# A change to a kernel

A Trainium2 kernel in raw Bass. Each change is traced through the code before it is run; then its result is given, and at the end why.

## The inputs

The reference program's inputs, by name, type and shape:

~~~text
x: float32 [32, 112, 512]
ctx_2048: float32 [32, 375, 512]
mask_BxS2_bf1: bool [32, 375]
L0_xattn_Wq: float32 [512, 512]
L0_xattn_Wk: float32 [512, 512]
L0_xattn_Wv: float32 [512, 512]
L0_xattn_Wo: float32 [512, 512]
L0_xattn_ln_gamma: float32 [512]
L0_xattn_ln_beta: float32 [512]
L0_xattn_gate: float32 [1]
~~~

## The kernel

This version passes the check below. Parts that the changes do not touch are left out, as marked.

~~~python
from contextlib import ExitStack
import concourse.bass as bass
from concourse import mybir
F32 = mybir.dt.float32
F32R = mybir.dt.float32r
U8 = mybir.dt.uint8
ALU = mybir.AluOpType
ACT = mybir.ActivationFunctionType
AX = mybir.AxisListType
B, T, S, D = 32, 112, 375, 512
HEADS, HD = 16, 32
KT = D // 128
HC = 128 // HD
ST, SP_ = 3, 125
SE = S + 1
GB = 4
GROUPS = B // GB
GN = GB * T
SLOTS = B * KT
TILES = B * T // 128
RING = 256
PAIRS = SLOTS // 2
HT = HC * T
BLK = HT // 32
NB = 6
VB = 3
XB = 4
QB = 3
SCALE = float(HD) ** -0.5
EPS = 1e-5
LOWEST = -3e38
WARM_UP = 9
PASSES = ((0, 0), (0, 1), (1, 0))
def xattn(nc, xT, x, ctx, ctxT, mask, wqT, wkT, wvT, woT, gamma, beta, gate, out, row_max):
    es = ExitStack()
    with es:
        def sb(name, shape, dt=F32):
            return es.enter_context(nc.sbuf_tensor(name, shape, dt))
        def sem(name):
            return es.enter_context(nc.semaphore(name))
        w_kvo = [sb(f"w_{w}", [128, 2, KT, D], F32R) for w in "kvo"]
        wk, wv, wo = w_kvo
        WN = KT * D
        QN = KT * T
        STAGED = 2 * GB * QN
        shared_q = sb("shared_q", [128, STAGED + QB * QN + 4 * WN])
# ... lines 47 to 53 left out
        q_kept = nc.dram_tensor("q_kept", (GROUPS, 128, GB * QN), F32, kind="Internal").ap()
        XR = 4 * KT * GN + 9 * 128
        shared_r = sb("shared_r", [128, XR], F32R)
        behind_r = nc.sbuf_base
        def cut_r(at, *shape):
            n = 1
            for k in shape:
                n *= k
            names = "abcd"[:len(shape)]
            ap = shared_r[:, at:at + n].rearrange(
                f"p ({' '.join(names)}) -> p {' '.join(names)}", **dict(zip(names, shape)))
            return at + n, ap
        at, xr = cut_r(0, 2, 2, KT, GN)
        at, cT = cut_r(0, 2, 2, KT, SE)
        at, oT = cut_r(at, 2, KT, RING)
# ... lines 69 to 75 left out
        place, at = {}, 0
# ... lines 77 to 82 left out
        XRAW = 2 * WN
        def cut_f(name):
            return shared_f[:, place[name]:place[name] + sizes[name]]
        xraw = shared_f[:, XRAW:XRAW + 2 * KT * GN].rearrange("p (g c n) -> p g c n", g=2, c=KT)
        MASK = XRAW + 2 * KT * GN
# ... lines 88 to 90 left out
        pv = cut_f("pv")
# ... lines 92 to 123 left out
        part_kept = nc.dram_tensor("part_kept", (32, HC, HT // 8), F32, kind="Internal").ap()
        share_kept = nc.dram_tensor("share_kept", (64, 32), F32, kind="Internal").ap()
        psum_all = es.enter_context(nc.psum_tensor("banks", [128, 8, 512], F32))
        bank = [psum_all[:, i, :] for i in range(8)]
        KB, VO = 6, 7
        SUMMED = B - 3
# ... lines 130 to 178 left out
        rstd_done = sem("rstd_done")
# ... lines 180 to 183 left out
        k_done = sem("k_done")
        v_mm = sem("v_mm")
        v_done = sem("v_done")
        s_mm = sem("s_mm")
        s_row = sem("s_row")
        s_out = sem("s_out")
# ... lines 190 to 195 left out
        exp_done = sem("exp_done")
        sum_half = sem("sum_half")
        sum_done = sem("sum_done")
        pv_mm = sem("pv_mm")
        pv_out = sem("pv_out")
        dsum_done = sem("dsum_done")
        rden_done = sem("rden_done")
        rspread_done = sem("rspread_done")
        o_norm = sem("o_norm")
        part_done = sem("part_done")
# ... lines 206 to 212 left out
        o_hi = sem("o_hi")
        o_done = sem("o_done")
        y_mm = sem("y_mm")
        xb_done = sem("xb_done")
# ... lines 217 to 227 left out
        wT = {"k": wkT, "v": wvT, "o": woT}
        def need(engine, s, value):
            if value > 0:
                engine.wait_ge(s, value)
        def q_bank(g, m):
            return bank[KT + (m + 2) % KT] if g else bank[m]
        def score_place(n, j):
            r = 3 * (n % 2) + j
            if r < 2:
                return (0, 1, 2, 3), (r, r, r, r)
            if r < 4:
                return (0, 1, 4, 5), (r, r, r - 2, r - 2)
            return (2, 3, 4, 5), (r - 2, r - 2, r - 2, r - 2)
        def score_view(n, j):
            banks, places = score_place(n, j)
            at = [512 * b + T * q for b, q in zip(banks, places)]
            whole = psum_all[0:SP_, 0, 0:T]
            return bass.AP(tensor=whole.tensor, offset=at[0],
                           ap=[whole.ap[0], [at[2] - at[0], 2], [512, 2], [1, T]])
        def whole(b):
            return 0 <= b < B - 1
        def pair(m):
            return 0 <= m < PAIRS
        def last_half(i):
            return pv[:, (B - 1) % 2 * HT + 2 * T * i:(B - 1) % 2 * HT + 2 * T * (i + 1)]
        def last_pair(i):
            return last_half(i).rearrange("p (c t) -> p c t", c=2)
        def pair_of(a, i):
            at = (B - 1) * T % RING
            return oT[:, a, 2 * i:2 * i + 2, at:at + T]
        x_rows = x.rearrange("b t d -> (b t) d")
        out_rows = out.rearrange("b t d -> (b t) d")
        def tile_of(b):
            return b - 1 - b // 8 if 0 <= b < B and b % 8 else None
        def tiles(b):
            return b - b // 8 if b > 0 else 0
        def pieces(b):
            at = b * T % RING
            n = min(T, RING - at)
            return [(0, at, n)] + ([(n, 0, T - n)] if n < T else [])
        def sums_of(b):
            return pv[:, b % 2 * HT:b % 2 * HT + HT].rearrange("p (c t) -> p c t", c=KT)
        def load_ctx(queue, m):
            need(queue, c_done, m - 2 * KT + 1)
            queue.dma_start(cn[:, m % (2 * KT), :], ctxT_v[m // KT, :, m % KT, :]) \
                .then_inc(ld_ctx[m % (2 * KT)], 16)
        def load_rows(queue, c):
            need(queue, stats_done, c)
            for part in (slice(0, 120), slice(120, SP_)):
                queue.dma_start(rows[part, :, :], rows_v[c, part, :, :]).then_inc(ld_rows, 16)
        @block.sync
        def _(sync):
            def load_xT(n):
                g = n % 2
                sync.dma_start(xraw[:, g, :, :], xT_v[:, :, n * GN:n * GN + GN]) \
                    .then_inc(ld_xT[g], 16)
            def load_w(w, dst):
                sync.dma_start(dst, wT[w].rearrange("(c p) n -> p c n", p=128)).then_inc(ld_w[w], 16)
            def load_x(t):
                need(sync, stored[t % XB], t // XB * 16)
                sync.dma_start(xy[:, t % XB, :], x_rows[128 * t:128 * t + 128, :]) \
                    .then_inc(ld_x[t % XB], 16)
            def store(t):
                sync.wait_ge(y_done, t + 1)
                sync.dma_start(out_rows[128 * t:128 * t + 128, :], xy[:, t % XB, :]) \
                    .then_inc(stored[t % XB], 16)
            def keep_q(n):
                sync.wait_ge(q_out, n * KT + KT)
                sync.dma_start(q_kept[n, :, :], staged[:, n % 2, :, :, :]
                               .rearrange("p b c t -> p (b c t)")).then_inc(kept[n % 2], 16)
            def load_q(c):
                if c < GB:
                    sync.wait_ge(kept[0], 16)
                if c >= QB:
                    sync.wait_ge(s_mm, 2 * (c - QB) + 2)
                sync.dma_start(qT[:, c % QB, :, :].rearrange("p c t -> p (c t)"),
                               q_kept[c // GB, :, c % GB * QN:c % GB * QN + QN]) \
                    .then_inc(ld_q[c % QB], 16)
# ... lines 306 to 343 left out
            def store_maxima(p):
                q = p % 2
                if p > 1:
                    sync.wait_ge(ld_max[q], p // 2 * 16)
                sync.wait_ge(quad_max, p + 1)
                sync.dma_start(bass.AP(
                    tensor=row_max.tensor, offset=q * 32 * HC * ST * BLK,
                    ap=[[ST * BLK, HC], [HC * ST * BLK, 32], [1, ST * BLK]]), rmax[:, q, :]) \
                    .then_inc(max_stored[q], 16)
            def load_maxima(p):
                q = p % 2
                sync.wait_ge(max_stored[q], p // 2 * 16 + 16)
                if p > 1:
                    sync.wait_ge(top_done, p - 1)
                sync.dma_start(x4[q][:, :], bass.AP(
                    tensor=row_max.tensor, offset=q * 32 * HC * ST * BLK,
                    ap=[[0, HC], [HC * ST * BLK, 32], [1, HC * ST * BLK]])).then_inc(ld_max[q], 16)
            def store_parts(b):
                need(sync, ld_parts, 16 * b)
                sync.wait_ge(part_done, b * KT + KT)
                sync.dma_start(bass.AP(tensor=part_kept.tensor, offset=0,
                                       ap=[[HT // 8, HC], [HC * HT // 8, 32], [1, HT // 8]]),
                               parts[:, :]).then_inc(parts_stored, 16)
            def load_parts(b):
                sync.wait_ge(parts_stored, 16 * b + 16)
                need(sync, whole_done, b)
                sync.dma_start(part4[:, :], part_kept.rearrange("a q k -> a (q k)")) \
                    .then_inc(ld_parts, 16)
            def store_shares(b):
                need(sync, ld_shares, 64 * b)
                sync.wait_ge(share_done, b + 1)
                sync.dma_start(share_kept.rearrange("(i r) a -> r i a", i=2),
                               share_rows[:, :].rearrange("r (i a) -> r i a", i=2)) \
                    .then_inc(shares_stored, 16)
            def load_shares(b):
                sync.wait_ge(shares_stored, 16 * b + 16)
                need(sync, o_norm, b)
                for h in range(HC):
                    sync.dma_start(rshare[HD * h:HD * h + HD, :].rearrange("p (u t) -> p u t", u=KT),
                                   bass.AP(tensor=share_kept.tensor, offset=T * h,
                                           ap=[[0, HD], [HT, KT], [1, T]])) \
                        .then_inc(ld_shares, 16)
            def summed(b):
                return 0 <= b < SUMMED
            for m in range(PAIRS):
                c, odd = divmod(m, 2)
                if summed(c - 2):
                    if odd:
                        store_shares(c - 2)
                    else:
                        store_parts(c - 2)
                store_maxima(2 * m)
# ... lines 396 to 398 left out
                if summed(c - 2):
                    if odd:
                        load_shares(c - 2)
                    else:
                        load_parts(c - 2)
                for n in (2 * m + 8, 2 * m + 9):
                    if n < SLOTS:
                        load_ctx(sync, n)
                if odd and c + 3 < B:
                    load_rows(sync, c + 3)
                if not odd:
                    if tile_of(c - 4) is not None:
                        store(tile_of(c - 4))
                    if QB <= c + 2 < B:
                        load_q(c + 2)
                if odd and tile_of(c) is not None and tile_of(c) >= XB:
                    load_x(tile_of(c))
            for t in range(tiles(B - 5), TILES):
# ... lines 417 to 420 left out
        def _(pool):
# ... lines 422 to 429 left out
            def mask_bias():
                pool.wait_ge(mask_out, 1)
                pool.tensor_scalar(maskT[0:SP_, :, :], maskT[0:SP_, :, :], -1.0, 3e38,
                                   ALU.add, ALU.mult).then_inc(mask_step, 1)
                pool.wait_ge(mask_step, 1)
                pool.tensor_scalar(maskT[0:SP_, :, :], maskT[0:SP_, :, :], 3e38, None, ALU.mult) \
                    .then_inc(mask_step, 1)
                pool.wait_ge(mask_step, 2)
            STEPS = 5
            steps = [0]
            def then(ins):
                ins.then_inc(ln_step, 1)
                steps[0] = steps[0] + 1
                pool.wait_ge(ln_step, steps[0])
            def row_statistics(c):
                P = SP_
# ... lines 446 to 452 left out
                if c > 1:
                    pool.wait_ge(s_out, (c - 1) * KT * ST)
                    pool.wait_ge(v_done, (c - 1) * ST)
                pool.tensor_tensor(rstd[:P, c % 2, :], tmp[:P, :], rs0[:P, :], ALU.mult) \
                    .then_inc(rstd_done, 1)
            def products(dst, raw, factor, s_step, s_ready):
                for k in range(KT):
                    to = dst if k == 0 else part
                    if k > 1:
                        pool.wait_ge(s_step, 2 * k - 1)
                    pool.tensor_scalar(to[:, :], raw[:, k, :], factor[:, k:k + 1], None, ALU.mult) \
                        .then_inc(s_step, 1)
                    if k > 0:
                        pool.wait_ge(s_step, 2 * k)
                        pool.tensor_tensor(dst[:, :], dst[:, :], part[:, :], ALU.add) \
                            .then_inc(s_step if k < KT - 1 else s_ready, 1)
            def context_lo(m):
                p, k = m // KT % 2, m % KT
                pool.wait_ge(c_hi, m + 1 - KT)
                pool.tensor_tensor(cT[:, p, 1, k, 0:S], cn[:, m % (2 * KT), :],
                                   cT[:, p, 0, k, 0:S].bitcast(F32), ALU.subtract) \
                    .then_inc(c_done, 1)
            def add_bias(t):
                pool.wait_ge(ld_x[t % XB], (t // XB + 1) * 16)
                pool.tensor_tensor(xy[:, t % XB, :], xy[:, t % XB, :], gbo[:, :], ALU.add) \
                    .then_inc(xb_done, 1)
            def result(t):
                pool.wait_ge(xb_done, t + 1)
                pool.wait_ge(y_out, t + 1)
                pool.tensor_tensor(xy[:, t % XB, :], xy[:, t % XB, :], gated[:, :], ALU.add) \
                    .then_inc(y_done, 1)
            def normalised(b):
                o = pv[:, b % 2 * HT:b % 2 * HT + HT]
                if b < SUMMED:
                    pool.wait_ge(ld_shares, 64 * b + 64)
                    pool.wait_ge(pv_out, b * KT + KT)
                    pool.tensor_tensor(o, o, rshare[:, :], ALU.mult).then_inc(o_norm, 1)
                else:
                    pool.wait_ge(rspread_done, b - SUMMED + 1)
                    pool.tensor_tensor(o, o, rspread[:, :], ALU.mult).then_inc(o_norm, 1)
            def low_half(b):
                pool.wait_ge(o_hi, b + 1)
                for t, at, n in pieces(b):
                    last = pool.tensor_tensor(oT[:, 1, :, at:at + n], sums_of(b)[:, :, t:t + n],
                                              oT[:, 0, :, at:at + n].bitcast(F32), ALU.subtract)
                last.then_inc(o_done, 1)
            def sum_chunks(p):
                q, h = p % NB, p % 2
                pool.wait_ge(exp_done, p * ST + 2)
                if p - 2 < SUMMED * KT:
                    need(pool, part_done, p - 1)
                else:
                    pool.wait_ge(pv_mm, p - 1)
                pool.tensor_tensor(psum[0:SP_, h, :], prob[0:SP_, q, 0, :], prob[0:SP_, q, 1, :],
                                   ALU.add).then_inc(sum_half, 1)
                pool.wait_ge(sum_half, p + 1)
                pool.wait_ge(exp_done, p * ST + 3)
                pool.tensor_tensor(psum[0:SP_, h, :], psum[0:SP_, h, :], prob[0:SP_, q, 2, :],
                                   ALU.add).then_inc(sum_done, 1)
            def slot_pair(m):
                c, odd = divmod(m, 2)
                if m == 0:
                    mask_bias()
                if pair(m - 2):
                    sum_chunks(2 * m - 4)
                    sum_chunks(2 * m - 3)
                if not odd and m >= 0:
                    if c > 2:
                        normalised(c - 3)
# ... lines 522 to 524 left out
                    if m == PAIRS - 2:
                        normalised(B - 3)
                    if c + 1 < B and c > 0:
                        row_statistics(c + 1)
                if odd and tile_of(c - 3) is not None:
                    result(tile_of(c - 3))
                if m == PAIRS - 2:
# ... lines 532 to 551 left out
            for w in "kvo":
                pool.wait_ge(w_done[w], KT)
            for q in range(NB):
                pool.memset(prob[96:128, q, :, :], LOWEST).then_inc(low_done, 1)
            pool.wait_ge(q_out, GROUPS * KT)
            for q in range(2):
                pool.memset(psum[96:128, q, :], 0.0).then_inc(low_done, 1)
            pool.wait_ge(low_done, NB + 2)
            pool.wait_ge(c_done, KT)
            for m in range(-1, PAIRS):
# ... lines 562 to 573 left out
        def _(act):
            def load_x0(k):
                act.dma_start(xraw[:, 0, k, :], xT_v[:, k, 0:GN]).then_inc(ld_x0[k], 16)
            load_x0(0)
            act.wait_ge(ident_step, 2)
            act.activation(tmp[:, :], half[:, :], ACT.Copy)
            for k in range(1, KT):
                load_x0(k)
            for k in range(KT):
                act.wait_ge(ld_wq[k], 16)
                act.activation(wq[:, 0, k, :], raw_q[:, k, :], ACT.Copy).then_inc(wq_hi, 1)
            act.wait_ge(ld_const, 48)
            act.activation(gat[:, :], gat[:, :], ACT.Tanh).then_inc(gate_done, 1)
            def q_group(n):
                if n > 1:
                    act.wait_ge(kept[n % 2], n // 2 * 16)
                for m in range(KT):
                    act.wait_ge(q_mm, n * KT + m + 1)
                    act.activation(staged[:, n % 2, :, m, :], q_bank(n % 2, m)[:, 0:GN]
                                   .rearrange("p (b t) -> p b t", t=T), ACT.Copy).then_inc(q_out, 1)
            def context_hi(m):
                c, k = divmod(m, KT)
                act.wait_ge(ld_ctx[m % (2 * KT)], (m // (2 * KT) + 1) * 16)
                if k == 0 and c > 1:
                    act.wait_ge(k_mm, (c - 1) * KT)
                    act.wait_ge(v_mm, (c - 1) * ST)
                act.activation(cT[:, c % 2, 0, k, 0:S], cn[:, m % (2 * KT), :], ACT.Copy) \
                    .then_inc(c_hi, 1)
            def weight_hi(w, raw, dst):
                for k in range(KT):
                    if w == "o":
                        act.wait_ge(ld_w[w], 16)
                    else:
                        act.wait_ge(centred[w], k + 1)
                    act.activation(dst[:, 0, k, :], raw[:, k, :], ACT.Copy).then_inc(w_hi[w], 1)
            q_group(0)
            q_group(1)
            weight_hi("o", raw_o, wo)
            weight_hi("k", raw_k, wk)
            q_group(2)
            weight_hi("v", raw_v, wv)
            q_group(3)
            act.wait_ge(bv_mm, 1)
            act.activation(bv[:, :], bv_bank, ACT.Copy, scale=float(D)).then_inc(bv_out, 1)
            q_group(4)
            q_group(5)
            act.wait_ge(bo_mm, 1)
            act.activation(gbo[:, :], bo_bank, ACT.Copy, scale=gat[:, 0:1]) \
                .then_inc(bo_out, 1)
            q_group(6)
            q_group(7)
            def scores_out(n):
                c, u = divmod(n, KT)
                act.wait_ge(s_mm, n // 2 + 1)
                if u == 0:
                    act.wait_ge(rstd_done, c + 1)
                if n == 0:
                    act.wait_ge(mask_step, 2)
                if n < NB:
                    act.wait_ge(low_done, n + 1)
                for j in range(ST):
                    act.activation(prob[0:SP_, n % NB, j, :]
                                   .rearrange("p (a h t) -> p a h t", a=2, h=2),
                                   score_view(n, j), ACT.Identity,
                                   bias=maskT[0:SP_, j, c:c + 1],
                                   scale=rstd[0:SP_, c % 2, j:j + 1]).then_inc(s_out, 1)
            def exponential(n):
                for j in range(ST):
                    act.wait_ge(sub_done, n * ST + j + 1)
                    act.activation(prob[0:SP_, n % NB, j, :], prob[0:SP_, n % NB, j, :],
                                   ACT.Exp, scale=SCALE).then_inc(exp_done, 1)
            def k_out(n):
                act.wait_ge(k_mm, n + 1)
                act.activation(kT[:, n % 2, :], bank[KB][:, 0:SE], ACT.Copy).then_inc(k_done, 1)
            def v_out(c, j, b=VO):
                act.wait_ge(v_mm, c * ST + j + 1)
                if j == 0:
                    act.wait_ge(rstd_done, c + 1)
                act.activation(v_sb[0:SP_, c % VB, j, :], bank[b][0:SP_, :], ACT.Copy,
                               scale=rstd[0:SP_, c % 2, j:j + 1]).then_inc(v_done, 1)
            def high_half(b):
                act.wait_ge(o_norm, b + 1)
                need(act, y_mm, (b * T - RING + T - 1) // 128 + 1)
                for t, at, n in pieces(b):
                    last = act.activation(oT[:, 0, :, at:at + n], sums_of(b)[:, :, t:t + n], ACT.Copy)
                last.then_inc(o_hi, 1)
            def gated_out(t, at=VO):
                act.wait_ge(y_mm, t + 1)
                need(act, y_done, t)
                act.activation(gated[:, :], bank[at], ACT.Copy, scale=gat[:, 0:1]) \
                    .then_inc(y_out, 1)
            def last_high(i):
                act.wait_ge(last_norm, i + 1)
                act.activation(pair_of(0, i), last_pair(i), ACT.Copy).then_inc(last_hi, 1)
            def weighted_out(p, b=KB):
                act.wait_ge(pv_mm, p + 2)
                if p == (B - 2) * KT:
                    act.wait_ge(dsum_done, 1)
                if p % KT == 0 and p > KT:
                    act.wait_ge(o_done, p // KT - 1)
                if p < SUMMED * KT:
                    act.wait_ge(sum_done, p + 2)
                    at = p % 8 * T
                    act.activation(pv[:, at:at + 2 * T], bank[b][:, 0:2 * T], ACT.Copy) \
                        .then_inc(pv_out, 2)
                    return
                to_pv = place["pv"] + p % 8 * T
                step = place["den"] + p % 4 * T - to_pv
                dst = shared_f[:, to_pv:to_pv + 2 * step] \
                    .rearrange("p (a n) -> p a n", a=2)[:, :, 0:2 * T]
                act.activation(dst, bank[b][:, 0:4 * T].rearrange("p (a n) -> p a n", a=2),
                               ACT.Copy).then_inc(pv_out, 2)
            def first_out(m):
                c, odd = divmod(m, 2)
                if not odd:
                    v_out(c, 0)
                elif c < B - 1:
                    v_out(c, 2)
                else:
                    gated_out(tile_of(c - 3))
            def second_out(m):
                c, odd = divmod(m, 2)
                if not odd:
                    v_out(c, 1)
                if odd and c < B - 1 and tile_of(c - 3) is not None:
                    gated_out(tile_of(c - 3))
            def slot_pair(m):
                c, odd = divmod(m, 2)
                if pair(m - 2):
                    exponential(2 * m - 3)
                if pair(m):
                    second_out(m)
                if pair(m - 3):
                    weighted_out(2 * m - 6)
                if pair(m):
                    scores_out(2 * m)
                if pair(m):
                    scores_out(2 * m + 1)
                if pair(m + 1):
                    k_out(2 * m + 2)
                if not odd and c > 2:
                    high_half(c - 3)
                if pair(m + 1):
                    first_out(m + 1)
                if m == PAIRS - 2:
                    high_half(B - 3)
                if m == -1:
                    act.wait_ge(mask_mm, 1)
                    act.activation(maskT[0:SP_, :, :],
                                   bank[3][0:SP_, 0:ST * B].rearrange("p (j b) -> p j b", j=ST),
                                   ACT.Copy).then_inc(mask_out, 1)
                for n in (2 * m + 6, 2 * m + 7):
                    if n < SLOTS:
                        context_hi(n)
                if pair(m + 1):
                    k_out(2 * m + 3)
                if pair(m - 1) and m < PAIRS - 1:
                    exponential(2 * m - 2)
            for m in range(-1, PAIRS):
                slot_pair(m)
            v_out(B - 1, 2)
            exponential(SLOTS - 4)
            weighted_out(SLOTS - 6)
            gated_out(TILES - 3, 1)
            high_half(B - 2)
            exponential(SLOTS - 3)
            exponential(SLOTS - 2)
            exponential(SLOTS - 1)
            gated_out(TILES - 2)
            last_high(0)
            last_high(1)
        @block.vector
        def _(dve):
            def split(src, hi, lo, s_hi, count, s_done):
                dve.tensor_copy(hi, src).then_inc(s_hi, 1)
                dve.wait_ge(s_hi, count)
                dve.tensor_tensor(lo, src, hi.bitcast(F32), ALU.subtract).then_inc(s_done, 1)
            for k in range(KT):
# ... lines 752 to 757 left out
                dve.tensor_tensor(xr[:, 0, 1, k, :], xraw[:, 0, k, :],
                                  xr[:, 0, 0, k, :].bitcast(F32), ALU.subtract) \
                    .then_inc(x0_done if k < KT - 1 else xr_done, 1)
            def x_group(n):
                i, g = divmod(n, 2)
                dve.wait_ge(ld_xT[g], (i + g) * 16)
                if n > 1:
                    dve.wait_ge(q_mm, (n - 1) * KT)
                split(xraw[:, g, :, :], xr[:, g, 0, :, :], xr[:, g, 1, :, :], xr_hi, n, xr_done)
            def statistics(c):
                dve.wait_ge(ld_rows, (c + 1) * 32)
                need(dve, rstd_done, c - 1)
                need(dve, stats_done, c)
                for j in range(ST):
                    dve.bn_stats(stats[0:SP_, j, :], rows[0:SP_, j, :]).then_inc(bn_step, 1)
                dve.wait_ge(bn_step, (c + 1) * ST)
                for j in range(ST):
                    last = dve.bn_aggr(mv[0:SP_, c % 2, j, :], stats[0:SP_, j, :])
                last.then_inc(stats_done, 1)
            def weight_lo(w, raw, dst):
                for k in range(KT):
                    dve.wait_ge(w_hi[w], k + 1)
                    dve.tensor_tensor(dst[:, 1, k, :], raw[:, k, :], dst[:, 0, k, :].bitcast(F32),
                                      ALU.subtract).then_inc(w_done[w], 1)
            def scaled_sum(w, raw, dst):
                dve.wait_ge(ld_w[w], 16)
                dve.tensor_scalar(dst[:, :], raw[:, 0, :], gam[:, 0:1], None, ALU.mult) \
                    .then_inc(sum_ready[w], 1)
                for k in range(1, KT):
                    dve.wait_ge(sum_ready[w], k)
                    dve.scalar_tensor_tensor(dst[:, :], raw[:, k, :], gam[:, k:k + 1], dst[:, :],
                                             ALU.mult, ALU.add).then_inc(sum_ready[w], 1)
            def centre(w, raw):
                dve.wait_ge(mean_mm[w], 1)
                if w == "v":
                    dve.wait_ge(b_ready, 1)
                for k in range(KT):
                    dve.scalar_tensor_tensor(raw[:, k, :], raw[:, k, :], gam[:, k:k + 1],
                                             mean_bank[w], ALU.mult, ALU.subtract) \
                        .then_inc(centred[w], 1)
# ... lines 798 to 822 left out
            def maxima_of(p):
                return bank[KB if p == SLOTS - 4 else 4 + p % 2][:, 0:HT]
            def join_maxima(p):
                dve.wait_ge(ld_max[p % 2], (p // 2 + 1) * 16)
                dve.tensor_reduce(top[:, p % 2, :], x4[p % 2][:, :].rearrange("p (a k) -> p k a", k=BLK),
                                  AX.X, ALU.max).then_inc(top_done, 1)
            def spread_maximum(p):
                dve.wait_ge(top_done, p + 1)
                dve.transpose(maxima_of(p).rearrange("p (k a) -> p k a", a=32),
                              top[:, p % 2, :].unsqueeze(2).to_broadcast([128, BLK, 32])) \
                    .then_inc(spread_done, 1)
            def quadrant_maxima(n):
                need(dve, max_stored[n % 2], n // 2 * 16)
                for j in range(ST):
                    dve.wait_ge(s_out, n * ST + j + 1)
                    last = dve.tensor_reduce(
                        rmax[:, n % 2, BLK * j:BLK * j + BLK],
                        prob[:, n % NB, j, :].rearrange("p (k a) -> p k a", a=32),
                        AX.X, ALU.max, apply_transpose=True)
                last.then_inc(quad_max, 1)
            def subtract_maximum(p):
                dve.wait_ge(spread_done, p + 1)
                for j in range(ST):
                    dve.tensor_tensor(prob[0:SP_, p % NB, j, :], prob[0:SP_, p % NB, j, :],
                                      maxima_of(p)[0:SP_, :], ALU.subtract).then_inc(sub_done, 1)
            def partial_sums(p):
                dve.wait_ge(sum_done, p + 1)
                if p % KT == 0:
                    need(dve, parts_stored, p // KT * 16)
                u = p % KT
                dve.tensor_reduce(parts[:, BLK * u:BLK * u + BLK],
                                  psum[:, p % 2, :].rearrange("p (k a) -> p k a", a=32),
                                  AX.X, ALU.add, apply_transpose=True).then_inc(part_done, 1)
            def shares(b):
                dve.wait_ge(ld_parts, 16 * b + 16)
                n = KT * BLK
                dve.tensor_reduce(whole_sum[:, 0:n], part4[:, :].rearrange("p (q k) -> p k q", q=HC),
                                  AX.X, ALU.add).then_inc(whole_done, 1)
                dve.wait_ge(whole_done, b + 1)
                dve.reciprocal(whole_sum[:, 0:n], whole_sum[:, 0:n]).then_inc(share_step, 1)
                dve.wait_ge(share_step, b + 2)
                need(dve, shares_stored, 16 * b)
                dve.transpose(share_rows[:, :], whole_sum[:, :]).then_inc(share_done, 1)
            def normalise(b):
                dve.wait_ge(pv_out, b * KT + KT)
                dve.tensor_reduce(dsum[:, :], den.rearrange("p (k a) -> p k a", a=32), AX.X, ALU.max,
                                  apply_transpose=True).then_inc(dsum_done, 1)
                dve.wait_ge(dsum_done, b - SUMMED + 1)
                dve.reciprocal(rden[:, :], dsum[:, :]).then_inc(rden_done, 1)
                dve.wait_ge(rden_done, b - SUMMED + 1)
                need(dve, o_norm, b)
                dve.transpose(rspread[:, :].rearrange("p (k a) -> p k a", a=32),
                              rden[:, :].unsqueeze(2).to_broadcast([128, BLK, 32])) \
                    .then_inc(rspread_done, 1)
            def half_divide(i):
                lo, hi = i * BLK // 2, (i + 1) * BLK // 2
                dve.wait_ge(pv_mm, SLOTS - 2 + 2 * i)
                dve.tensor_reduce(dsum[:, lo:hi], half_den[i][:, 0:2 * T]
                                  .rearrange("p (k a) -> p k a", a=32), AX.X, ALU.max,
# ... lines 882 to 885 left out
                if i == 0:
                    dve.wait_ge(o_norm, B - 1)
                    dve.wait_ge(o_done, B - 1)
                dve.transpose(rspread[:, 32 * lo:32 * hi].rearrange("p (k a) -> p k a", a=32),
                              rden[:, lo:hi].unsqueeze(2).to_broadcast([128, hi - lo, 32])) \
# ... lines 891 to 894 left out
            def last_low(i):
                dve.wait_ge(last_hi, i + 1)
                dve.tensor_tensor(pair_of(1, i), last_pair(i), pair_of(0, i).bitcast(F32),
                                  ALU.subtract).then_inc(last_done[i], 1)
            def last_result():
                dve.wait_ge(xb_done, TILES)
                dve.wait_ge(y_mm, TILES)
                dve.wait_ge(y_done, TILES - 1)
                y = xy[:, (TILES - 1) % XB, :]
                dve.scalar_tensor_tensor(y, bank[1], gat[:, 0:1], y, ALU.mult, ALU.add) \
                    .then_inc(y_done, 1)
            def slot_pair(m):
                c, odd = divmod(m, 2)
                if odd and c + 2 < B and c + 2 > 2:
                    statistics(c + 2)
                if m == 0:
                    statistics(2)
                if m == PAIRS - 2:
                    normalise(B - 3)
                if odd and 0 <= c - 2 < SUMMED:
                    shares(c - 2)
                if pair(m - 1):
                    join_maxima(2 * m - 2)
                    join_maxima(2 * m - 1)
                quadrant_maxima(2 * m)
                quadrant_maxima(2 * m + 1)
                if pair(m - 1):
                    spread_maximum(2 * m - 2)
                    spread_maximum(2 * m - 1)
                    subtract_maximum(2 * m - 2)
                    subtract_maximum(2 * m - 1)
                for p in (2 * m - 4, 2 * m - 3):
                    if 0 <= p < SUMMED * KT:
                        partial_sums(p)
            for m in range(PAIRS - 1):
                slot_pair(m)
            join_maxima(SLOTS - 4)
            dve.wait_ge(pv_out, SLOTS - 6)
            spread_maximum(SLOTS - 4)
            subtract_maximum(SLOTS - 4)
# ... lines 935 to 952 left out
        def _(pe):
            def product(dst, pairs, start=True, stop=True):
                for k, (l, m) in enumerate(pairs):
                    last = pe.matmul(dst, l, m, start=(start and k == 0),
                                     stop=(stop and k == len(pairs) - 1))
                return last
            def q_group(n):
                pe.wait_ge(xr_done, n + 1)
                for m in range(KT):
                    if n > 1:
                        pe.wait_ge(q_out, (n - 2) * KT + m + 1)
                    if n == 2 and m == 3:
                        pe.wait_ge(centred["k"], KT)
                    if n == 4 and m == 3:
                        pe.wait_ge(bv_out, 1)
                    if n == 3 and m == 3:
                        pe.wait_ge(centred["v"], KT)
                    if n == 6 and m == 3:
                        pe.wait_ge(bo_out, 1)
                    for k in range(KT):
                        for e, (a, c) in enumerate(PASSES):
                            last = q_pass(n % 2, k, m, a, c, e)
                    last.then_inc(q_mm, 1)
            def q_pass(g, k, m, a, c, e):
                return pe.matmul(q_bank(g, m)[:, 0:GN],
                                 wq[:, a, k, 128 * m:128 * m + 128], xr[:, g, c, k, :],
                                 start=(k == 0 and e == 0),
                                 stop=(k == KT - 1 and e == len(PASSES) - 1))
            def mean(w, total, behind_q):
                pe.wait_ge(sum_ready[w], KT)
                pe.wait_ge(q_out, behind_q)
                pe.matmul(mean_bank[w], mean_w[:, :], total[:, :], start=True, stop=True) \
                    .then_inc(mean_mm[w], 1)
            def beta_through_v():
                pe.wait_ge(b_ready, 1)
                pe.wait_ge(q_out, 3 * KT)
                for m in range(KT):
                    last = pe.matmul(bv_bank[:, m:m + 1], sum_b[:, 128 * m:128 * m + 128],
                                     ones[:, 0:1], start=True, stop=True)
                last.then_inc(bv_mm, 1)
            def beta_through_o():
                pe.wait_ge(bo_ready, 1)
                pe.wait_ge(q_out, 5 * KT)
                pe.matmul(bo_bank, mean_w[:, :], gated[:, :], start=True, stop=True) \
                    .then_inc(bo_mm, 1)
            def first_q_group():
                for k in range(KT):
                    for e, (a, c) in enumerate(((0, 0), (1, 0), (0, 1))):
                        if e == 0:
                            pe.wait_ge(x0_hi, k + 1)
                            pe.wait_ge(wq_hi, k + 1)
                        elif e == 1:
                            pe.wait_ge(wq_done, k + 1)
                        elif k < KT - 1:
                            pe.wait_ge(x0_done, k + 1)
                        else:
                            pe.wait_ge(xr_done, 1)
                        for m in range(KT):
                            last = q_pass(0, k, m, a, c, e)
                            if k == KT - 1 and e == len(PASSES) - 1:
                                last.then_inc(q_mm, 1)
            pe.wait_ge(ident_done, 3)
            for _ in range(WARM_UP):
                pe.matmul(bank[7][:, 0:128], ident[:, :], ident[:, :], start=True, stop=True)
            first_q_group()
            q_group(1)
            mean("k", sum_k, KT)
            q_group(2)
            mean("v", sum_v, 2 * KT)
            q_group(3)
            beta_through_v()
            q_group(4)
            q_group(5)
            beta_through_o()
            for n in range(6, GROUPS):
                q_group(n)
            def project_k(n):
                c, u = divmod(n, KT)
                if u == 0:
                    pe.wait_ge(c_done, (c + 1) * KT)
                    pe.wait_ge(pad_done, c % 2 + 1)
                    if n == 0:
                        for w in "kvo":
                            pe.wait_ge(w_done[w], KT)
                if n % 2:
                    pe.wait_ge(k_done, n)
                else:
                    need(pe, k_done, n)
                    need(pe, pv_out, n - 6)
                product(bank[KB][:, 0:SE],
                        [(wk[:, a, k, 128 * u:128 * u + 128], cT[:, c % 2, d, k, :])
                         for k in range(KT) for a, d in PASSES]).then_inc(k_mm, 1)
            def project_v(c, j):
                if c == 0 and j == 0:
                    pe.wait_ge(q_out, GROUPS * KT)
                if j == 0:
                    need(pe, y_out, tiles(c - 4))
                need(pe, v_done, c * ST + j)
                product(bank[VO][0:SP_, :],
                        [(cT[:, c % 2, d, k, SP_ * j:SP_ * j + SP_], wv[:, a, k, :])
                         for k in range(KT) for a, d in PASSES]).then_inc(v_mm, 1)
            def output(b, behind_v, at=VO):
                pe.wait_ge(o_done, b + 1)
                pe.wait_ge(v_done, behind_v)
                at_row = 128 * tile_of(b) % RING
                product(bank[at],
                        [(oT[:, a, k, at_row:at_row + 128], wo[:, d, k, :])
                         for k in range(KT) for a, d in PASSES]).then_inc(y_mm, 1)
            def last_output():
                pe.wait_ge(y_out, TILES - 2)
                for i in range(2):
                    pe.wait_ge(last_hi, i + 1)
                    for a, d in ((0, 0), (0, 1), (1, 0)):
                        if a == 1:
                            pe.wait_ge(last_done[i], 1)
                        for k in (2 * i, 2 * i + 1):
                            last = pe.matmul(bank[1], oT[:, a, k, RING - 128:RING], wo[:, d, k, :],
                                             start=(k + a + d == 0), stop=(k == KT - 1 and a == 1))
                last.then_inc(y_mm, 1)
            def scores(n):
                c, u = divmod(n, KT)
                pe.wait_ge(k_done, n + 1)
                if u == 0:
                    pe.wait_ge(ld_q[c % QB], (c // QB + 1) * 16)
                if n % 2 == 0:
                    need(pe, s_out, n * ST)
                for j in range(ST):
                    banks, places = score_place(n, j)
                    if n % 2 == 0 and j == 2:
                        need(pe, sub_done, (n - 2) * ST)
                    if n % 2 and j == 1:
                        pe.wait_ge(s_row, n // 2 + 1)
                    for h in range(HC):
                        part = slice(HD * h, HD * h + HD)
                        last = pe.matmul(bank[banks[h]][0:SP_, T * places[h]:T * places[h] + T],
                                         kT[part, n % 2, SP_ * j:SP_ * j + SP_],
                                         qT[part, c % QB, u, :], start=True, stop=True)
                    if n % 2 == 0 and j == 1:
                        last.then_inc(s_row, 1)
                if n % 2:
                    last.then_inc(s_mm, 1)
            def weighted(p, j, dst):
                c, u = divmod(p, KT)
                for h in range(HC):
                    col = HD * (HC * u + h)
                    last = pe.matmul(dst[HD * h:HD * h + HD, :], v_sb[0:SP_, c % VB, j, col:col + HD],
                                     prob[0:SP_, p % NB, j, T * h:T * h + T],
                                     start=(j == 0), stop=(j == ST - 1))
                return last
            def denominator(term, dst, start, stop):
                for h in range(HC):
                    last = pe.matmul(dst[HD * h:HD * h + HD, :], ones[0:SP_, :],
                                     term[0:SP_, T * h:T * h + T], start=start, stop=stop)
                return last
            def weighted_sums(p, to):
                pe.wait_ge(v_done, (p // KT + 1) * ST)
                pe.wait_ge(exp_done, (p + 2) * ST)
                for q in range(2):
                    for j in range(ST):
                        last = weighted(p + q, j, to[:, q * T:q * T + T])
                if p < SUMMED * KT:
                    last.then_inc(pv_mm, 2)
                    return
                for q in range(2):
                    pe.wait_ge(sum_done, p + q + 1)
                    denominator(psum[:, q, :], to[:, (2 + q) * T:(3 + q) * T], True, True) \
                        .then_inc(pv_mm, 1)
            def last_weighted_sums(p):
                q, i = p % 2, p % KT // 2
                at = slice(q * T, q * T + T)
                for j in range(ST):
                    pe.wait_ge(exp_done, p * ST + j + 1)
                    weighted(p, j, half_bank[i][:, at])
                    last = denominator(prob[:, p % NB, j, :], half_den[i][:, at],
                                       j == 0, j == ST - 1)
                last.then_inc(pv_mm, 1)
            def transpose_mask():
                pe.wait_ge(mask_f_done, 1)
                for j in range(ST):
                    last = pe.transpose(bank[3][0:SP_, B * j:B * j + B],
                                        mask_f[0:B, SP_ * j:SP_ * j + SP_], ident[0:B, 0:B])
                last.then_inc(mask_mm, 1)
            def slot_pair(m):
                c, odd = divmod(m, 2)
                project_k(2 * m)
                if not odd:
                    project_v(c, 0)
                elif c < B - 1:
                    project_v(c, 2)
                else:
                    output(c - 3, c * ST + 2)
                if m == 0:
                    transpose_mask()
                project_k(2 * m + 1)
                if not odd:
                    project_v(c, 1)
                if odd and c < B - 1 and tile_of(c - 3) is not None:
                    output(c - 3, c * ST + ST)
                if pair(m - 3):
                    pe.wait_ge(k_done, 2 * m + 2)
                    weighted_sums(2 * m - 6, bank[KB])
                if m == 0:
                    pe.wait_ge(mask_out, 1)
                scores(2 * m)
                scores(2 * m + 1)
            pe.wait_ge(q_out, (GROUPS - 1) * KT + 2)
            for m in range(PAIRS):
                slot_pair(m)
            pe.wait_ge(y_out, TILES - 3)
            project_v(B - 1, 2)
            pe.wait_ge(sub_done, (SLOTS - 3) * ST)
            weighted_sums(SLOTS - 6, bank[KB])
            pe.wait_ge(s_out, SLOTS * ST)
            output(B - 3, B * ST - 1, 1)
            pe.wait_ge(v_done, B * ST)
            last_weighted_sums(SLOTS - 4)
            last_weighted_sums(SLOTS - 3)
            output(B - 2, B * ST)
            pe.wait_ge(pv_out, SLOTS - KT)
            last_weighted_sums(SLOTS - 2)
            last_weighted_sums(SLOTS - 1)
            last_output()
def kernel(x, ctx_2048, mask_BxS2_bf1, L0_xattn_Wq, L0_xattn_Wk, L0_xattn_Wv, L0_xattn_Wo,
           L0_xattn_ln_gamma, L0_xattn_ln_beta, L0_xattn_gate):
    import numpy as np
    import concourse.bacc as bacc
    from concourse.bass_utils import run_bass_kernel_spmd
    x = np.ascontiguousarray(x)
    arrays = {
        "in_xT": np.ascontiguousarray(x.reshape(B * T, D).T),
        "in_x": x,
        "in_ctx": np.ascontiguousarray(ctx_2048),
        "in_ctxT": np.ascontiguousarray(np.asarray(ctx_2048).transpose(0, 2, 1)),
        "in_mask": np.ascontiguousarray(mask_BxS2_bf1).view(np.uint8),
        "in_wqT": np.ascontiguousarray(np.asarray(L0_xattn_Wq).T),
        "in_wkT": np.ascontiguousarray(np.asarray(L0_xattn_Wk).T),
        "in_wvT": np.ascontiguousarray(np.asarray(L0_xattn_Wv).T),
        "in_woT": np.ascontiguousarray(np.asarray(L0_xattn_Wo).T),
        "in_gamma": np.ascontiguousarray(np.asarray(L0_xattn_ln_gamma).reshape(KT, 128).T),
        "in_beta": np.ascontiguousarray(np.asarray(L0_xattn_ln_beta).reshape(KT, 128).T),
        "in_gate": np.ascontiguousarray(L0_xattn_gate),
    }
    nc = bacc.Bacc("TRN2", target_bir_lowering=False, num_devices=1)
    args = [nc.dram_tensor(n, a.shape, mybir.dt.from_np(a.dtype), kind="ExternalInput").ap()
            for n, a in arrays.items()]
    out = nc.dram_tensor("out", (B, T, D), F32, kind="ExternalOutput").ap()
    row_stats = nc.dram_tensor("row_stats", (B, 2 * S), F32, kind="Internal").ap()
    xattn(nc, *args, out, row_stats)
    return run_bass_kernel_spmd(nc, [arrays], core_ids=[0]).results[0]["out"]
~~~

## The check

Each version is built for the chip and then run in the instruction-level simulator with its race detector on. The run must end, and the outputs must be finite and agree with the reference within bounds. A version can fail by a data race, a semaphore race, a deadlock, NaN or inf, wrong values, a read of memory that it has not written, or a refusal by the build. The simulator fills memory that was never written with NaN and refuses most reads of bytes that still belong to an earlier tile.

## Change 1, to the kernel above

~~~diff
--- before.py
+++ after.py
@@ -665,18 +665,18 @@
             def last_high(i):
                 act.wait_ge(last_norm, i + 1)
                 act.activation(pair_of(0, i), last_pair(i), ACT.Copy).then_inc(last_hi, 1)
+            def batch_out(b):
+                act.wait_ge(pv_mm, b * KT + KT)
+                act.wait_ge(sum_done, b * KT + 2)
+                need(act, o_done, b - 1)
+                act.activation(pv[:, b % 2 * HT:b % 2 * HT + HT], bank[KB][:, 0:HT], ACT.Copy) \
+                    .then_inc(pv_out, KT)
             def weighted_out(p, b=KB):
                 act.wait_ge(pv_mm, p + 2)
                 if p == (B - 2) * KT:
                     act.wait_ge(dsum_done, 1)
                 if p % KT == 0 and p > KT:
                     act.wait_ge(o_done, p // KT - 1)
-                if p < SUMMED * KT:
-                    act.wait_ge(sum_done, p + 2)
-                    at = p % 8 * T
-                    act.activation(pv[:, at:at + 2 * T], bank[b][:, 0:2 * T], ACT.Copy) \
-                        .then_inc(pv_out, 2)
-                    return
                 to_pv = place["pv"] + p % 8 * T
                 step = place["den"] + p % 4 * T - to_pv
                 dst = shared_f[:, to_pv:to_pv + 2 * step] \
@@ -703,7 +703,9 @@
                     exponential(2 * m - 3)
                 if pair(m):
                     second_out(m)
-                if pair(m - 3):
+                if odd and 0 < c <= SUMMED:
+                    batch_out(c - 1)
+                if 2 * m - 6 >= SUMMED * KT:
                     weighted_out(2 * m - 6)
                 if pair(m):
                     scores_out(2 * m)
@@ -1026,6 +1028,10 @@
             beta_through_o()
             for n in range(6, GROUPS):
                 q_group(n)
+            def evicted(n):
+                if n - 6 > SUMMED * KT:
+                    return n - 6
+                return (n // KT - 1) * KT if n % KT == 0 else (n // KT - 1) * KT
             def project_k(n):
                 c, u = divmod(n, KT)
                 if u == 0:
@@ -1034,11 +1040,9 @@
                     if n == 0:
                         for w in "kvo":
                             pe.wait_ge(w_done[w], KT)
-                if n % 2:
-                    pe.wait_ge(k_done, n)
-                else:
-                    need(pe, k_done, n)
-                    need(pe, pv_out, n - 6)
+                need(pe, k_done, n)
+                if n % 2 == 0:
+                    need(pe, pv_out, evicted(n))
                 product(bank[KB][:, 0:SE],
                         [(wk[:, a, k, 128 * u:128 * u + 128], cT[:, c % 2, d, k, :])
                          for k in range(KT) for a, d in PASSES]).then_inc(k_mm, 1)
@@ -1104,15 +1108,19 @@
                     last = pe.matmul(dst[HD * h:HD * h + HD, :], ones[0:SP_, :],
                                      term[0:SP_, T * h:T * h + T], start=start, stop=stop)
                 return last
+            def weighted_batch(b):
+                pe.wait_ge(v_done, b * ST + ST)
+                for p in range(b * KT, b * KT + KT):
+                    pe.wait_ge(exp_done, p * ST + ST)
+                    for j in range(ST):
+                        last = weighted(p, j, bank[KB][:, p % KT * T:p % KT * T + T])
+                last.then_inc(pv_mm, KT)
             def weighted_sums(p, to):
                 pe.wait_ge(v_done, (p // KT + 1) * ST)
                 pe.wait_ge(exp_done, (p + 2) * ST)
                 for q in range(2):
                     for j in range(ST):
                         last = weighted(p + q, j, to[:, q * T:q * T + T])
-                if p < SUMMED * KT:
-                    last.then_inc(pv_mm, 2)
-                    return
                 for q in range(2):
                     pe.wait_ge(sum_done, p + q + 1)
                     denominator(psum[:, q, :], to[:, (2 + q) * T:(3 + q) * T], True, True) \
@@ -1148,7 +1156,10 @@
                     project_v(c, 1)
                 if odd and c < B - 1 and tile_of(c - 3) is not None:
                     output(c - 3, c * ST + ST)
-                if pair(m - 3):
+                if odd and 0 < c <= SUMMED:
+                    pe.wait_ge(k_done, 2 * m + 2)
+                    weighted_batch(c - 1)
+                if 2 * m - 6 >= SUMMED * KT:
                     pe.wait_ge(k_done, 2 * m + 2)
                     weighted_sums(2 * m - 6, bank[KB])
                 if m == 0:
~~~

### Trace

**1. The hunks.**
- ACT: `batch_out(b)` is new. It waits on `pv_mm`, `sum_done` and `o_done`, reads `bank[KB][:, 0:HT]`, writes one half of `pv`, and adds KT = 4 to `pv_out`.
- ACT: `weighted_out` loses its branch for `p < SUMMED * KT`, including `act.wait_ge(sum_done, p + 2)`.
- ACT `slot_pair`: `batch_out(c - 1)` runs at odd m; `weighted_out` runs only from p = 116.
- PE: `evicted(n)` is new, and `project_k` waits `pv_out` for it.
- PE: `weighted_batch(b)` is new; `weighted_sums` loses its early return.
- PE `slot_pair`: the matching calls.

**2. Constants and trips.** B = 32, so SUMMED = 29, SLOTS = 128, PAIRS = 64, HT = 448. Batch b runs at c = b + 1 odd, so m = 2b + 3: b = 0 at m = 3, b = 28 at m = 59. `weighted_sums` then runs at m = 61, 62, 63 for p = 116, 118, 120. No p is skipped or repeated. `pv_out` is 116 after batch 28, then 118, 120, 122, as the later waits count.

**3. Does bank KB stay safe between keys and sums?** Batch b writes KB after `pe.wait_ge(k_done, 2 * m + 2)`, so both key products of the slot have been copied out. The next writer is `project_k(4b + 8)`, with `evicted` = (b + 2 - 1)·4 = 4b + 4, exactly the value after `batch_out(b)`. For b = 28 that is n = 120, which waits 116. n = 122: 116 > 116 is false, so 116, correct. n = 124 waits 118, n = 126 waits 120. The odd n writes behind `k_done` n, and no sum lies between it and the even n. Closed by `need(pe, pv_out, evicted(n))`.

**4. Are the accumulation groups legal?** Columns p%4·112 to +112 end at 448, inside 512 fp32 words. By the Trainium skill on PSUM, `first_mm` clears bits, not data, over the bank and the written quadrants. Each head's three-j group in one quadrant is interleaved with the other heads' groups, which lie in other quadrants (`dst[HD * h:HD * h + HD, :]`). The next p starts only after the previous p's j = 2. No open group shares bank and quadrant with another.

**5. Can the tighter `exp_done` wait hang?** PE at m = 2b + 3 waits `exp_done` up to (4b + 4)·3 before `scores(4b + 6)`. ACT runs `exponential(2 * m - 3)` = 4b + 3 at the top of that slot. It needs `sub_done` from DVE slot 2b + 2, whose `quadrant_maxima(4b + 4)` and (4b + 5) need scores of PE slot 2b + 2. All of that is earlier than the wait. The chain does not come back to the batch; no cycle here.

**6. Is the `pv` half free?** `batch_out(b)` writes half b % 2, last held by b - 2. `need(act, o_done, b - 1)` says batches 0 to b - 2 have had `low_half`, the last reader. Pool reads the new sums behind `pool.wait_ge(pv_out, b * KT + KT)`. The order holds.

**7. Which waits went with the removed branch?** `act.wait_ge(sum_done, p + 2)` did more than its place suggests: ACT later overwrites `prob`, which Pool's `sum_chunks` reads. `prob` has NB = 6 slots, so `scores_out(n)` overwrites the data of n - 6. In slot m, ACT writes n = 2m and 2m + 1 over p = 2m - 6 and 2m - 5; the old wait in that same slot was `sum_done` 2m - 4, covering both. Does the new wait cover every slot?

**8. Odd slot m = 2b + 3.** ACT overwrites p = 4b and 4b + 1. `act.wait_ge(sum_done, b * KT + 2)` is 4b + 2, so both chunk sums have finished. Covered.

**9. Even slot m = 2b + 4.** ACT overwrites p = 4b + 2 and 4b + 3 through `scores_out(4b + 8)` and (4b + 9). No `batch_out` runs at even m, and the next one, at m = 2b + 5, comes after these writes. With b = 0: `scores_out(8)` writes `prob[0:SP_, 2, j, :]`, while Pool's `sum_chunks(2)` reads `prob[0:SP_, 2, 0..2, :]` in Pool slot 3. `sum_done` need only have reached 2. Is there another chain requiring `sum_done` 3 or 4 before that write?

**10. Indirect chains for b = 0, n = 8.**
- `act.wait_ge(s_mm, n // 2 + 1)` = 5: PE `scores(8)` at j = 2 needs `sub_done` 18, so subtracts through p = 5, in DVE slot 3. There `subtract_maximum` stands before `partial_sums(2)`, the instruction that waits `sum_done` 3. DVE slot 2 only reached `partial_sums(1)`, so `sum_done` 2.
- `act.wait_ge(rstd_done, c + 1)` = 3: `row_statistics(2)`, called in Pool slot 2, before Pool slot 3's `sum_chunks(2)`.
- Sync `store_parts(0)` waits `part_done` 4, but in sync slot 4, ahead of `store_maxima(8)`, whose input is the result of `scores_out(8)` and (9). Queries for c = 2 are loaded in sync slot 0.
- PE reading `prob` is ordered by the batch before `scores`; this says nothing of Pool.
- `high_half` waits `o_norm` only after the score copies and only for c > 2.

**11. Could the left-out Pool lines order it?** `project_k(8)` waits `c_done` 12, made by Pool's `context_lo`, whose calls in `slot_pair` are left out. ACT produces `context_hi(10)` and (11) in slot 2. The Pool loop starts at m = -1 with `c_done` at KT already waited for, where ACT's pieces are 4 and 5. That fits Pool using 2m + 6 and 2m + 7, so pieces 10 and 11 in Pool slot 2, before `sum_chunks(2)`. An unseen later placement could add an order; the printed lines do not show one.

**12. Middle and last trips.** b = 13: `scores_out(60)` overwrites p = 54, with only `sum_done` 54 required, and `sum_chunks(54)` produces 55. b = 28: m = 60, `scores_out(120)` overwrites p = 114, required `sum_done` 114, where 115 is needed. `weighted_out` starts only at m = 61, and its own `sum_done` guard sits in PE's `weighted_sums(116)`, later. The hole occurs in every even slot from 4 to 60.

**13. Weighing.** KB, `pv`, `evicted` and progress close. The remaining fault is Pool's read of `prob` for p = 4b + 2 and 4b + 3 against ACT's overwrite by `scores_out`. Engines run independently, as the Trainium skill says, and no printed semaphore joins these two accesses. Values may survive if Pool is early, but a detector should name the unordered pair first, around ACT slot 4. The doubt is the unseen placement of `context_lo`. Forecast: a data race on `prob`.

Verdict before the run: it fails with a data race (chance of passing: 12 in 100).

### Result

The version failed with a data race.

~~~text
RaceCondition: Single-core race (core 0)
WRITE(shared_q) without proper synchronization with prior op READ(shared_q) which is Pool instruction #68, but this WRITE is only synchronized with Pool instructions through #67.
Prior Instruction I-1946 :  PL TensorTensor wait:S[part_done]>=1 out=[dt.float32@shared_f_set+6704:[[8160, 125], [1, 448]]] in=[dt.float32@shared_q_set+7616:[[13120, 125], [1, 448]], dt.float32@shared_q_set+8064:[[13120, 125], [1, 448]]] op=AluOpType.add  update:S[sum_half]++1
Current Instruction I-3881 : ACT Activation wait:S[rstd_done]>=3 out=[dt.float32@shared_q_set+7616:[[13120, 125], [1, 448]]] in=[dt.float32@banks_set:[[4096, 125], [512, 4], [1, 112]], dt.float32@maskT_set+2:[[96, 125], [1, 1]], dt.float32@rstd_set:[[6, 125], [1, 1]], 0] func=ActivationFunctionType.Identity  update:S[s_out]++1
~~~

## Trying a fix

Steps 7 to 10 found it. Pool I-1946 is `sum_chunks(2)` (`part_done` 1, offsets 7616 and 8064); ACT I-3881 is `scores_out(8)` (`rstd_done` 3), overwriting slot 2. A repair can wait for `sum_done` at every overwrite of `prob`, in `scores_out`.

~~~diff
--- before.py
+++ after.py
@@ -632,4 +632,5 @@
                 if n < NB:
                     act.wait_ge(low_done, n + 1)
+                need(act, sum_done, n - NB + 1)
                 for j in range(ST):
                     act.activation(prob[0:SP_, n % NB, j, :]
~~~

`scores_out(n)` now waits until `sum_chunks(n - NB)` has finished, in odd and even slots alike. In slot m the highest count is 2m - 4, which Pool reaches in its slot m - 1 from exponentials ACT has already issued, so no cycle is expected. At n = 127 the count is 122, already needed by `weighted_sums(120)`. The remaining risk is a second ordering that the removed even-slot waits supplied to left-out lines; the printed chains show none. Chance of passing: 88 in 100.

The patched version passed the check.

The run confirms the order that `need(act, sum_done, n - NB + 1)` supplies; the patched version was not run on a chip. The patch cures the fault and keeps the batching, but ties ACT's even slots to Pool's chunk sums again. In `batch_out`, `act.wait_ge(sum_done, b * KT + 2)` is now superfluous: `scores_out(4b + 7)` asks for the same count in that slot. It could be dropped.

## Why change 1 failed

With no barrier between, a slot may be reused only after its last reader on another engine has been waited for, directly or through a chain of waits; the message and the code show this for the pair. Before the change, `weighted_out` supplied that wait in odd and even slots, ahead of the score copies.

A chip could be harmed: the Trainium skill's architecture page calls unsynced concurrent access a real hazard. A late Pool would add raw scores into the denominators. That was not run.

The trace in hindsight. Step 9 decided it, and step 10's conclusion that no other chain orders the pair is borne out.

Step 10 has two false statements. One is "Queries for c = 2 are loaded in sync slot 0". At m = 0 the guard `QB <= c + 2 < B` reads 3 <= 2, so that slot loads none; the loop's first is `load_q(3)` at m = 2. The other gives `store_maxima(8)` the results of `scores_out(8)` and (9): it stores `rmax[:, q, :]` with q = 0, which `quadrant_maxima(8)` makes from `scores_out(8)` alone. The finding depends on neither.

Step 11 rested on left-out `context_lo` calls; the message settles that doubt for n = 8. Step 12's later pairs, up to n = 120 against p = 114, follow from the printed waits, but no message names them. The patched version's wait covers them too.

To carry over. When per-slot work is merged into fewer calls, list the waits the removed call made for other accesses on the same engine. For each reused buffer slot, recount whether the remaining waits cover its last reader in the skipped slots too.
